# A change to a kernel

A Trainium2 kernel in raw Bass. Each change is traced through the code before it is run; then its result is given, and at the end why.

## The inputs

From the reference program:

~~~python
kernel_name = 'mk_vit_tower_postln_d1_tok_img1024_r4_6b3ebd'
~~~

The reference program's inputs, by name, type and shape:

~~~text
x: float32 [16, 3, 96, 96]
L0_tok_W_lin: float32 [256, 768]
L0_tok_b_lin: float32 [256]
L0_tok_class_token: float32 [1, 1, 256]
L0_tok_position_embeddings: float32 [1, 37, 256]
L0_attn_Wq: float32 [256, 1024]
L0_attn_Wk: float32 [256, 1024]
L0_attn_Wv: float32 [256, 512]
L0_attn_Wa: float32 [256, 8]
L0_attn_Wb: float32 [256, 8]
L0_attn_Wg: float32 [256, 512]
L0_attn_Wo: float32 [512, 256]
L0_attn_A_log: float32 [8]
L0_attn_dt_bias: float32 [8]
L0_attn_conv_q: float32 [1024, 4]
L0_attn_conv_k: float32 [1024, 4]
L0_attn_conv_v: float32 [512, 4]
L0_attn_o_norm_w: float32 [64]
L0_ffn_weight_q: int8 [256, 256]
L0_ffn_weight_scale: float32 [256]
L0_ffn_bias: float32 [256]
~~~

## The kernel

This version passes the check below. Parts that the changes do not touch are left out, as marked.

~~~python
from contextlib import ExitStack
import numpy as np
import concourse.bass as bass
from concourse import mybir
F32 = mybir.dt.float32
BF16 = mybir.dt.bfloat16
I8 = mybir.dt.int8
I32 = mybir.dt.int32
ALU = mybir.AluOpType
ACT = mybir.ActivationFunctionType
AX = mybir.AxisListType
P = 128
NSEQ, T = 16, 37
NCP = NSEQ // 2
SEAT = 64
NTOK = NSEQ * T
HSEQ = NSEQ // 2
HTOK = HSEQ * T
D = 256
DC = D // P
NF = 6
NPATCH = T - 1
HPATCH = HSEQ * NPATCH
H, KD, VD = 8, 128, 64
NPAIR = H // 2
NCH = 2 * H
KS = 4
ROWS = SEAT + T
XW = 2 * T
DROWS = 48
BETA_ROW = 32
EPS_NORM2 = 1e-12
EPS_RMS = 1e-5
EPS_LN = 1e-5
EPS_Q = 1e-6
EULER = float(np.e)
MAGIC = 12582912.0
WARM = 8
CUTS = (0, 8, 18, 28, T)
FIRST_STEP = T - 1
OUT_ROWS = ((28, T), (18, 28), (8, 18), (4, 8), (0, 4))
NDRAM = 3
NOUT = len(OUT_ROWS)
PIECES = ((0, 512), (512, NTOK))
FIRST_PIECES = ((0, HTOK), (HTOK, 512), (512, NTOK))
N_FIRST = 13 + NOUT
N_ZEROED = N_FIRST + 3
NT = 5
TAIL = NTOK - (NT - 1) * P
GROUPS = ((0, 1), (2, 3), (4,))
NG = len(GROUPS)
LN_STEPS = tuple(2 * len(g) + 1 for g in GROUPS)
Q_STEPS = tuple(len(g) + 2 for g in GROUPS)
def rows_of(n):
    return P if n < NT - 1 else TAIL
def group_of(n):
    return n // 2
def vit_layer(nc, xT, wlin, wq, wk, wv, wg, wab, wo, pos, vecs, taps, adt, onw, idn, wffn, fvec, out):
    with ExitStack() as ctx:
        def sb(name, shape, dt=F32):
            return ctx.enter_context(nc.sbuf_tensor(name, shape, dt))
        def bank2(name):
            return ctx.enter_context(nc.psum_tensor(name, [P, 2, 512], F32))
        def sem(name):
            return ctx.enter_context(nc.semaphore(name))
        def scratch(name, shape):
            return nc.dram_tensor(name, shape, F32, kind="Internal").ap()
        z_rows = scratch("z_rows", (BETA_ROW + H, NTOK))
        e_rows = scratch("e_rows", (H, 2, NCP, DROWS, XW))
        w_rows = [scratch(f"w_rows{j}", (2, hi - lo, SEAT, T)) for j, (lo, hi) in enumerate(OUT_ROWS[:NDRAM])]
        x_sb = sb("x_sb", [P, 2, NF, HPATCH])
        wlin_sb = sb("wlin_sb", [P, NF, D])
        ident = sb("ident", [P, P])
        pos_sb = sb("pos_sb", [P, DC, T])
        vec_sb = sb("vec_sb", [P, 2, DC])
        tap_sb = sb("tap_sb", [P, NPAIR * 5 * KS])
        wab_sb = sb("wab_sb", [P, DC, BETA_ROW + H])
        adt_sb = sb("adt_sb", [P, 2])
        onw_sb = sb("onw_sb", [P, 1])
        wkq_sb = sb("wkq_sb", [P, 2, NPAIR, DC, 2 * KD])
        wv_sb = sb("wv_sb", [P, NPAIR, DC, 2 * VD])
        wg_sb = sb("wg_sb", [P, NPAIR, DC, 2 * VD])
        wo_sb = sb("wo_sb", [P, NPAIR, D])
        wf8 = sb("wf8", [P, DC * D // 4], I32)
        wf = sb("wf", [P, DC, D], BF16)
        fv_sb = sb("fv_sb", [P, 2, D])
        idb16 = sb("idb16", [P, P], BF16)
        hT = sb("hT", [P, DC, NTOK])
        clsp = sb("clsp", [P, DC])
        posb = sb("posb", [P, DC, NPATCH])
        conv = [sb(f"conv{j}", [P, NTOK]) for j in range(3)]
        KQ = sb("KQ", [P, H, NSEQ, 2, T])
        squares = sb("squares", [P, H, NTOK])
        qsq = [squares[:, j, :] for j in range(H)]
        e_sb = [sb(f"e_sb{j}", [P, NCP * XW]) for j in range(3)]
        z_sb = sb("z_sb", [BETA_ROW + H, NTOK])
        za, zb, zabs, ztanh, btanh, zpos, alpha_pos, alpha_neg, alpha_row, beta = [
            sb(n, [P, T]) for n in ("za", "zb", "zabs", "ztanh", "btanh", "zpos", "alpha_pos", "alpha_neg", "alpha_row", "beta")]
        expA = sb("expA", [P, 1])
        euler = sb("euler", [P, 1])
        silu_warm = sb("silu_warm", [P, 1])
        diag = sb("diag", [P, T * T])
        dec = sb("dec", [P, T * T])
        X = sb("X", [P, T, 2, T])
        n2c, rk2, cs, nk, rn = [sb(n, [P, T]) for n in ("n2c", "rk2", "cs", "nk", "rn")]
        tmp = sb("tmp", [P, 19 * 18])
        Ls = sb("Ls", [P, T, T])
        half_c = sb("half_c", [P, 1])
        Wout = [sb(f"Wout{j}", [P, hi - lo, T]) for j, (lo, hi) in enumerate(OUT_ROWS)]
        Wt = sb("Wt", [ROWS, NCP, H, T])
        xv = [sb(f"xv{j}", [P, NTOK]) for j in range(2)]
        vdiag = sb("vdiag", [P, NPAIR * KS, P])
        vT = [sb(f"vT{j}", [P, NSEQ * SEAT]) for j in range(2)]
        Vt = wkq_sb[:, :, :, :, :].rearrange("p a b c d -> p (a b c d)").rearrange("p (q n c) -> p q n c", q=NPAIR, c=P)
        ones = sb("ones", [P, VD])
        blk = sb("blk", [P, P])
        nqe = x_sb[:, :, :, :].rearrange("p a f n -> p (a f n)")[:, 0:NPAIR * NTOK].rearrange("p (q t) -> p q t", t=NTOK)
        gateT = sb("gateT", [P, NPAIR, NTOK])
        norm_tiles = squares[:, NPAIR:2 * NPAIR, :].rearrange("p q (x t) -> p (q x) t", x=2)
        osq = [norm_tiles[:, j, :] for j in range(2)]
        rs_o = [norm_tiles[:, 2 + j, :] for j in range(6)]
        OT = squares[:, 0:NPAIR, :]
        mq_bias = sb("mq_bias", [P, 1])
        q_bias = sb("q_bias", [P, 1])
        mhalf_c = sb("mhalf_c", [P, 4])
        kq_flat = KQ[:, :, :, :, :].rearrange("p h n x t -> p (h n x t)")
        def tiles_in(j):
            return kq_flat[:, j * NT * D:(j + 1) * NT * D].rearrange("p (n d) -> p n d", d=D)
        h1, h1b, hr, f2, x2, res = [tiles_in(j) for j in range(6)]
        alpha = wlin_sb[:, :, :].rearrange("p j d -> p (j d)")[:, 0:T * T].rearrange("p (s t) -> p s t", t=T)
        wlin_flat = wlin_sb[:, :, :].rearrange("p j d -> p (j d)").bitcast(BF16)
        hq = wlin_flat[:, 0:NT * D].rearrange("p (n d) -> p n d", d=D)
        hqT = wlin_flat[:, NT * D:2 * NT * D].rearrange("p (n c t) -> p n c t", c=DC, t=P)
        st1 = sb("st1", [P, NT, 6])
        mv1 = sb("mv1", [P, NT, 2])
        rs1 = sb("rs1", [P, NT])
        amax = sb("amax", [P, NT])
        qs = sb("qs", [P, NT])
        rqs = sb("rqs", [P, NT])
        st2 = sb("st2", [P, NT, 6])
        mv2 = sb("mv2", [P, NT, 2])
        ve = sb("ve", [P, 2, NT])
        rs2 = sb("rs2", [P, NT])
        nm1 = sb("nm1", [P, NT])
        nmr = sb("nmr", [P, NT])
        warm = sb("warm", [P, 512], BF16)
        PB = [bank2(f"PB{j}") for j in range(3)]
        SC = bank2("SC")
        def flat(j):
            return PB[j][:, :, :].rearrange("p a b -> p (a b)")[:, 0:NTOK]
        BANK = [PB[j][:, x, :] for j in range(3) for x in range(2)] + [SC[:, 0, :]]
        PX = [BANK[n // 2][0:rows_of(n), n % 2 * D:n % 2 * D + D] for n in range(NT)]
        PF = PX
        PO = BANK[3:7]
        PSS = SC[:, 1, 0:HTOK]
        PQT = [PO[group_of(n)].bitcast(BF16)[:, (n % 2) * DC * P:(n % 2 + 1) * DC * P].rearrange("p (c t) -> p c t", c=DC)[:, :, 0:rows_of(n)]
               for n in range(NT)]
        small_loaded = sem("small_loaded")
        patch_loaded = [sem(f"patch_loaded{j}") for j in range(NF)]
        late_patch_loaded = [sem(f"late_patch_loaded{j}") for j in range(NF)]
        wk_loaded = [sem(f"wk_loaded{p}") for p in range(NPAIR)]
        wq_loaded = [sem(f"wq_loaded{p}") for p in range(NPAIR)]
        ident_loaded = sem("ident_loaded")
        wv_loaded = sem("wv_loaded")
        wg_loaded = sem("wg_loaded")
        tail_loaded = sem("tail_loaded")
        zeroed = sem("zeroed")
        warm_zeroed = sem("warm_zeroed")
        patch_done = sem("patch_done")
        h_step = sem("h_step")
        z_done = sem("z_done")
# ... lines 172 to 202 left out
        unit_taken = sem("unit_taken")
# ... lines 204 to 213 left out
        ss_done = sem("ss_done")
        ssn_made = sem("ssn_made")
        rsl_made = sem("rsl_made")
        rs_made = sem("rs_made")
        og_made = sem("og_made")
        ot_made = sem("ot_made")
        wo_ready = sem("wo_ready")
        ffn_weights_made = sem("ffn_weights_made")
# ... lines 222 to 242 left out
        def by_parity(x):
            return x.rearrange("p (n s t) -> p s n t", s=2, t=T)
        W_READS = 16 * 2 * NDRAM
        W_DIRECT = 16 * 2 * sum(hi - lo for lo, hi in OUT_ROWS[NDRAM:])
        block = ctx.enter_context(nc.Block())
        def steps_before(s):
            return 2 * (FIRST_STEP - s)
        def e_store(q, h, par):
            return q.dma_start(e_rows[h, par].rearrange("n s c -> s n c"),
                               e_sb[h % 3][par * SEAT:par * SEAT + DROWS, :].rearrange("s (n c) -> s n c", c=XW))
        def x_read(q, h):
            return q.dma_start(X[h:P:H, :, :, :].rearrange("p s x t -> p (s x t)"),
                               e_rows[h].rearrange("x n s c -> (x n) (s c)")[:, 0:T * XW])
        def w_store(q, j, par):
            return q.dma_start(w_rows[j][par].rearrange("s p t -> p s t"), Wout[j][par * SEAT:(par + 1) * SEAT, :, :])
        def w_read(q, j, par):
            lo, hi = OUT_ROWS[j]
            return q.dma_start(Wt[par * SEAT + lo:par * SEAT + hi, :, :, :].rearrange("s n h t -> s (n h t)"),
                               w_rows[j][par].rearrange("s p t -> s (p t)"))
        def w_row(q, j, par, s):
            to = par * SEAT + s
            return q.dma_start(Wt[to:to + 1, :, :, :].rearrange("s n h t -> s (n h t)"),
                               Wout[j][par * SEAT:(par + 1) * SEAT, s - OUT_ROWS[j][0], :])
# ... lines 266 to 302 left out
            def rows_back(j):
                sp.wait_ge(w_stored[j], 32)
                for par in range(2):
                    w_read(sp, j, par).then_inc(w_early, 16)
            def rows_direct(j):
                sp.wait_ge(wout_made[j], 1)
                for s in range(*OUT_ROWS[j]):
                    w_row(sp, j, 0, s).then_inc(w_last, 16)
# ... lines 311 to 327 left out
        def _(gp):
            gp.memset(diag[:, :], 0.0).then_inc(zeroed, 1)
            for j in range(2):
                gp.memset(vT[j][:, :].rearrange("p (n s) -> p n s", s=SEAT)[:, :, T:], 0.0).then_inc(zeroed, 1)
            gp.memset(ones[:, :], 1.0).then_inc(zeroed, 1)
            gp.memset(blk[:, :], 0.0).then_inc(zeroed, 1)
            for j in range(NOUT):
                gp.memset(Wout[j][:, :, :], 0.0).then_inc(zeroed, 1)
            gp.memset(mq_bias[:, :], -EPS_NORM2 * EPS_RMS).then_inc(zeroed, 1)
            gp.memset(q_bias[:, :], EPS_NORM2 * EPS_RMS).then_inc(zeroed, 1)
            gp.memset(mhalf_c[:, :], -0.5).then_inc(zeroed, 1)
            gp.memset(half_c[:, :], 0.5).then_inc(zeroed, 1)
# ... lines 340 to 348 left out
            def tap_diagonals():
                gp.wait_ge(ident_loaded, 16)
                gp.wait_ge(small_loaded, 16 * 5)
                for p in range(NPAIR):
                    for d in range(KS):
                        i = (p * 5 + 4) * KS + KS - 1 - d
                        gp.tensor_scalar(vdiag[:, p * KS + d, :], ident[:, :], tap_sb[:, i:i + 1], None, ALU.mult).then_inc(vdiag_made, 1)
            def square_q(h):
                gp.wait_ge(silu_done, 2 * h + 2)
                q = KQ[:, h, :, 1, :]
                gp.tensor_tensor(qsq[h].rearrange("p (n t) -> p n t", t=T), q, q, ALU.mult).then_inc(qsq_made, 1)
            def out_weights():
                gp.wait_ge(tail_loaded, 16 * 4)
                gp.tensor_scalar(wo_sb[:, :, :], wo_sb[:, :, :], onw_sb[:, 0:1], None, ALU.mult).then_inc(wo_ready, 1)
            def ffn_weights():
                gp.tensor_copy(wf[:, :, :].rearrange("p c n -> p (c n)"), wf8[:, :].bitcast(I8)).then_inc(ffn_weights_made, 1)
                gp.wait_ge(ident_loaded, 16)
                gp.tensor_copy(idb16[:, :], ident[:, :]).then_inc(ffn_weights_made, 1)
            def decays():
                gp.wait_ge(small_loaded, 16 * 5)
                gp.tensor_tensor(expA[:, :], euler[:, :], adt_sb[:, 0:1], ALU.pow).then_inc(adt_exp, 1)
                gp.wait_ge(alpha_act, 2)
                gp.tensor_scalar(ztanh[:, :], ztanh[:, :], 0.5, 0.5, ALU.mult, ALU.add).then_inc(alpha_pool, 1)
                gp.wait_ge(alpha_pool, 1)
                gp.wait_ge(adt_exp, 1)
                gp.tensor_tensor(alpha_neg[:, :], ztanh[:, :], expA[:, :].broadcast_to([P, T]), ALU.pow).then_inc(alpha_pool, 1)
                gp.wait_ge(zpos_made, 1)
                gp.tensor_tensor(alpha_pos[:, :], euler[:, :].broadcast_to([P, T]), zpos[:, :], ALU.pow).then_inc(alpha_pool, 1)
                gp.wait_ge(alpha_pool, 3)
                gp.tensor_tensor(alpha_row[:, :], alpha_neg[:, :], alpha_pos[:, :], ALU.mult).then_inc(alpha_pool, 1)
            def row_norm():
                gp.wait_ge(solve_pre, 3)
                gp.tensor_tensor(nk[:, :], n2c[:, :], half_c[:, :].broadcast_to([P, T]), ALU.pow).then_inc(nk_made, 1)
                gp.wait_ge(nk_made, 1)
                gp.tensor_tensor(rn[:, :], cs[:, :], nk[:, :], ALU.mult).then_inc(rn_made, 1)
            def row_out(j):
                lo, hi = OUT_ROWS[j]
                t0 = max(c for c in CUTS if c <= lo)
                gp.wait_ge(rn_made, 1)
                gp.wait_ge(zeroed, N_ZEROED)
                gp.wait_ge(solve_step, steps_before(lo))
                gp.tensor_tensor(Wout[j][:, :, t0:], X[:, lo:hi, 1, t0:], rn[:, lo:hi].unsqueeze(2).broadcast_to([P, hi - lo, T - t0]),
                                 ALU.mult).then_inc(wout_made[j], 1)
            gp.wait_ge(zeroed, N_ZEROED)
            gp.wait_ge(patch_done, 2 * DC)
# ... lines 394 to 403 left out
            def deviation(g, norm):
                step, rs, made = ((ln1_step, rs1, rs1_made), (ln2_step, rs2, rs2_made))[norm]
                t = slice(GROUPS[g][0], GROUPS[g][-1] + 1)
                gp.wait_ge(step[g], LN_STEPS[g])
                gp.tensor_tensor(rs[:, t], ve[:, norm, t], mhalf_c[:, 0:len(GROUPS[g])], ALU.pow).then_inc(made, 1)
            def with_bias(n):
                gp.wait_ge(h1_made, n + 1)
                r = rows_of(n)
                gp.tensor_tensor(h1b[0:r, n, :], h1[0:r, n, :], fv_sb[0:r, 1, :], ALU.add).then_inc(h1b_made, 1)
            def residual(n):
                gp.wait_ge(scaled_made, n + 1)
                gp.wait_ge(h1b_made, n + 1)
                gp.tensor_tensor(x2[:, n, :], f2[:, n, :], h1b[:, n, :], ALU.add).then_inc(x2_made[0], 1)
            deviation(0, 0)
            with_bias(0)
# ... lines 419 to 430 left out
        def _(act):
# ... lines 432 to 436 left out
            def bank_of(c):
                return flat((c + 2) % 3)
            def tap0(c):
                act.wait_ge(proj_done, c + 1)
                if c > 2:
                    act.wait_ge(silu_done, c - 2)
                i = ((c // 4) * 5 + c % 4) * KS + KS - 1
                act.activation(conv[c % 3][:, :], bank_of(c), ACT.Copy,
                               scale=tap_sb[:, i:i + 1]).then_inc(conv0_made, 1)
            def silu(c):
                act.wait_ge(tapped, 3 * c + 3)
                act.activation(KQ[:, c // 2, :, c % 2, :], conv[c % 3][:, :].rearrange("p (n t) -> p n t", t=T), ACT.Silu).then_inc(silu_done, 1)
            def copy_e(h):
                act.wait_ge(scores_done, h + 1)
                if h > 2:
                    act.wait_ge(e_stored[(h - 3) % 2], 32 * ((h - 3) // 2 + 1))
                act.activation(e_sb[h % 3][:, :].rearrange("p (b c) -> p b c", b=2), SC[:, :, 0:NCP * XW // 2], ACT.Copy).then_inc(e_copied, 1)
            def unit_bank(u):
                return flat(u % 3)
            def copy_xv(p):
                act.wait_ge(unit_done, p + 1)
                if p > 1:
                    act.wait_ge(vconv_done, p - 1)
                act.activation(xv[p % 2][:, :], unit_bank(p), ACT.Copy).then_inc(xv_copied, 1)
            def silu_v(p):
                act.wait_ge(vconv_done, p + 1)
                if p > 1:
                    act.wait_ge(vtrans_done, p - 1)
                act.activation(vT[p % 2][:, :].rearrange("p (b n s) -> p b n s", b=2, s=SEAT)[:, :, :, 0:T],
                               PB[p % 3][:, :, 0:HTOK].rearrange("p b (n t) -> p b n t", t=T), ACT.Silu).then_inc(v_silu, 1)
            def scaled_l(first, last):
                for s in range(first, last - 1, -1):
                    if s == FIRST_STEP:
                        act.wait_ge(solve_pre, 3)
                    if s + 1 in CUTS[1:]:
                        act.wait_ge(decayed, len(CUTS) - CUTS.index(s + 1))
                    act.activation(Ls[:, s, 0:s], X[:, 0:s, 0, s], ACT.Copy, scale=cs[:, s:s + 1]).then_inc(l_scaled, 1)
            def copy_vt(p):
                act.wait_ge(vtrans_done, p + 1)
                act.activation(Vt[0:ROWS, p, :, :].rearrange("p (b n) c -> p b (n c)", b=2), SC[0:ROWS, :, :], ACT.Copy).then_inc(v_copied, 1)
            def gate(p, u):
                act.wait_ge(unit_done, u + 1)
                act.activation(gateT[:, p, :], unit_bank(u), ACT.Silu).then_inc(unit_taken, 1)
            def q_floor(p, u):
                act.wait_ge(unit_done, u + 1)
                act.activation(nqe[:, p, :], unit_bank(u), ACT.Relu, bias=mq_bias[:, 0:1],
                               scale=EPS_RMS).then_inc(unit_taken, 1)
            act.wait_ge(small_loaded, 16 * 5)
            act.activation(silu_warm[:, :], adt_sb[:, 0:1], ACT.Silu)
            tap0(0)
            act.wait_ge(z_done, 1)
            act.activation(z_sb[:, :].rearrange("p (a n) -> p a n", a=2), SC[0:BETA_ROW + H, :, 0:HTOK], ACT.Copy).then_inc(z_copied, 1)
            tap0(1)
            silu(0)
# ... lines 491 to 495 left out
            act.wait_ge(z_loaded, 16 * 4)
            act.activation(zabs[:, :], za[:, :], ACT.Abs, bias=adt_sb[:, 1:2]).then_inc(zabs_made, 1)
            act.activation(btanh[:, :], zb[:, :], ACT.Tanh, scale=0.5).then_inc(alpha_act, 1)
            act.wait_ge(zabs_made, 1)
            act.activation(ztanh[:, :], zabs[:, :], ACT.Tanh, scale=0.5).then_inc(alpha_act, 1)
            silu(3)
            copy_e(0)
# ... lines 503 to 515 left out
            silu(9)
            copy_e(3)
            tap0(11)
            silu(10)
            tap0(12)
            silu(11)
            copy_e(4)
            tap0(13)
            silu(12)
            copy_e(5)
            tap0(14)
            silu(13)
            tap0(15)
            act.wait_ge(alpha_pool, 4)
            act.wait_ge(alpha_zeroed, 1)
            act.activation(alpha[:, :, 1:], alpha_row[:, 1:].unsqueeze(1).broadcast_to([P, T, T - 1]), ACT.Copy).then_inc(alpha_spread, 1)
            silu(14)
            copy_e(6)
            silu(15)
            copy_xv(0)
            copy_e(7)
            act.wait_ge(e_copied, H)
            e_store(act, H - 1, 1).then_inc(late_e_stored, 16)
            copy_xv(1)
            silu_v(0)
            copy_xv(2)
            scaled_l(FIRST_STEP, 29)
            silu_v(1)
            copy_vt(0)
            copy_xv(3)
            scaled_l(28, 20)
            silu_v(2)
            copy_vt(1)
            silu_v(3)
            copy_vt(2)
            scaled_l(19, 1)
            copy_vt(3)
            for p in range(NPAIR):
                gate(p, 4 + p)
            for p in range(NPAIR):
                q_floor(p, 8 + p)
            def square_o(i):
                act.wait_ge(o_done, i + 1)
                if i > 1:
                    act.wait_ge(ss_done, i - 1)
                for s in range(2):
                    act.activation(by_parity(osq[i % 2])[:, s], PO[(2 * i + s) % 4][:, 0:HTOK // 2].rearrange("p (n t) -> p n t", t=T),
                                   ACT.Square).then_inc(osq_made, 1)
            def log_ss(i):
                act.wait_ge(ssn_made, i + 1)
                act.activation(rs_o[i % 6], rs_o[i % 6], ACT.Ln, bias=q_bias[:, 0:1]).then_inc(rsl_made, 1)
            def inverse_root(i):
                act.wait_ge(rsl_made, i + 1)
                act.activation(rs_o[i % 6], rs_o[i % 6], ACT.Exp, scale=-0.5).then_inc(rs_made, 1)
            def norm1(n):
                act.wait_ge(nm1_made, group_of(n) + 1)
                r = rows_of(n)
                act.activation(h1[0:r, n, :], PX[n], ACT.Identity, bias=nm1[0:r, n:n + 1],
                               scale=rs1[0:r, n:n + 1]).then_inc(h1_made, 1)
            def rounded(n):
                g, r = group_of(n), rows_of(n)
                act.wait_ge(q_step[g], Q_STEPS[g])
                act.activation(hr[0:r, n, :], h1[0:r, n, :], ACT.Copy, bias=MAGIC, scale=rqs[0:r, n:n + 1]).then_inc(hr_made, 1)
            def integers(n):
                r = rows_of(n)
                act.wait_ge(hr_made, n + 1)
                act.activation(hq[0:r, n, :], hr[0:r, n, :], ACT.Copy, bias=-MAGIC).then_inc(hq_made, 1)
            def norm2(n):
                act.wait_ge(nmr_made, 1)
                act.activation(res[:, n, :], x2[:, n, :], ACT.Identity, bias=nmr[:, n:n + 1],
                               scale=rs2[:, n:n + 1]).then_inc(res_made, 1)
            for j in range(NDRAM, NOUT):
                act.wait_ge(wout_made[j], 1)
                for s in range(*OUT_ROWS[j]):
                    w_row(act, j, 1, s).then_inc(w_last, 16)
            act.activation(silu_warm[:, :], expA[:, :], ACT.Ln)
            square_o(0)
            square_o(1)
            log_ss(0)
            square_o(2)
            log_ss(1)
            square_o(3)
            log_ss(2)
            square_o(4)
            log_ss(3)
            square_o(5)
            log_ss(4)
            square_o(6)
            inverse_root(0)
            square_o(7)
            for i in range(1, 5):
                inverse_root(i)
            for i in range(5, 8):
                log_ss(i)
            for i in range(5, 8):
                inverse_root(i)
            norm1(0)
            norm1(1)
            rounded(0)
            rounded(1)
            integers(0)
            integers(1)
            norm1(2)
            norm1(3)
            norm1(4)
            rounded(2)
            rounded(3)
            integers(2)
            integers(3)
            rounded(4)
            integers(4)
            norm2(0)
            norm2(1)
        @block.vector
        def _(dve):
            dve.memset(warm[:, :], 0.0).then_inc(warm_zeroed, 1)
            dve.wait_ge(small_loaded, 16 * 5)
            for m in range(DC):
                dve.tensor_scalar(posb[:, m, :], pos_sb[:, m, 1:T], vec_sb[:, 0, m:m + 1], None, ALU.add).then_inc(h_step, 1)
            dve.tensor_tensor(clsp[:, :], vec_sb[:, 1, :], pos_sb[:, :, 0], ALU.add).then_inc(h_step, 1)
            dve.wait_ge(h_step, 3)
            hv = hT[:, :, :].rearrange("p c (n t) -> p c n t", t=T)
            for m in range(DC):
                dve.tensor_copy(hv[:, m, :, 0], clsp[:, m:m + 1].broadcast_to([P, NSEQ])).then_inc(h_step, 1)
            for half in range(2):
                for m in range(DC):
                    dve.wait_ge(patch_done, half * DC + m + 1)
                    src = PB[m][:, half, 0:HPATCH].rearrange("p (n t) -> p n t", t=NPATCH)
                    dve.tensor_tensor(hv[:, m, half * HSEQ:(half + 1) * HSEQ, 1:T], src,
                                      posb[:, m:m + 1, :].broadcast_to([P, HSEQ, NPATCH]),
                                      ALU.add).then_inc(h_step, 1)
            def conv_taps(c):
                y = conv[c % 3][:, :].rearrange("p (n t) -> p n t", t=T)
                x = flat((c + 2) % 3).rearrange("p (n t) -> p n t", t=T)
                for d in range(1, KS):
                    if d == 1:
                        dve.wait_ge(conv0_made, c + 1)
                    else:
                        dve.wait_ge(tapped, 3 * c + d - 1)
                    i = ((c // 4) * 5 + c % 4) * KS + KS - 1 - d
                    dve.scalar_tensor_tensor(y[:, :, d:], x[:, :, 0:T - d], tap_sb[:, i:i + 1], y[:, :, d:],
                                             ALU.mult, ALU.add).then_inc(tapped, 1)
            conv_taps(0)
            conv_taps(1)
            conv_taps(2)
            conv_taps(3)
            dve.wait_ge(z_loaded, 16 * 4)
            dve.tensor_scalar(zpos[:, :], za[:, :], adt_sb[:, 1:2], 0.0, ALU.add, ALU.max).then_inc(z_step, 1)
            dve.wait_ge(z_step, 1)
            dve.wait_ge(adt_exp, 1)
            dve.tensor_scalar(zpos[:, :], zpos[:, :], expA[:, 0:1], -1.0, ALU.mult, ALU.mult).then_inc(zpos_made, 1)
            conv_taps(4)
            conv_taps(5)
            conv_taps(6)
            conv_taps(7)
            dve.wait_ge(alpha_act, 1)
            dve.tensor_scalar(beta[:, :], btanh[:, :], 1.0, None, ALU.add).then_inc(beta_dve, 1)
            for c in range(8, 12):
                conv_taps(c)
# ... lines 675 to 679 left out
            dve.wait_ge(zeroed, N_ZEROED)
            dve.tensor_tensor_scan(dec[:, :], alpha[:, :, :].rearrange("p s t -> p (s t)"), diag[:, :], 0.0, ALU.mult, ALU.add).then_inc(decay_scanned, 1)
            dve.wait_ge(x_loaded, 16 * H)
            x_flat = X[:, :, :, :].rearrange("p s x t -> p (s x t)")
            dve.tensor_scalar(n2c[:, :], x_flat[:, 0:T * XW:XW + 1], EPS_NORM2, None, ALU.max).then_inc(solve_pre, 1)
            dve.wait_ge(solve_pre, 1)
            dve.reciprocal(rk2[:, :], n2c[:, :]).then_inc(solve_pre, 1)
            dve.wait_ge(solve_pre, 2)
            dve.wait_ge(beta_dve, 1)
            dve.tensor_tensor(cs[:, :], rk2[:, :], beta[:, :], ALU.mult).then_inc(solve_pre, 1)
            dve.wait_ge(decay_scanned, 1)
            def decay(b):
                lo, hi = CUTS[b], CUTS[b + 1]
                part = X[:, 0:hi, :, lo:hi]
                dve.tensor_tensor(part, part, dec[:, :].rearrange("p (s t) -> p s t", t=T)[:, 0:hi, lo:hi]
                                  .unsqueeze(2).broadcast_to([P, hi, 2, hi - lo]), ALU.mult).then_inc(decayed, 1)
            for b in range(len(CUTS) - 2, -1, -1):
                decay(b)
            def solve(s):
                rows = T - s
                if s + 1 in CUTS[1:]:
                    dve.wait_ge(decayed, len(CUTS) - CUTS.index(s + 1))
                if s < FIRST_STEP:
                    dve.wait_ge(solve_step, steps_before(s))
                dve.wait_ge(l_scaled, FIRST_STEP - s + 1)
                part = tmp[:, 0:s * rows].rearrange("p (s t) -> p s t", t=rows)
                dve.tensor_tensor(part, X[:, s:s + 1, 1, s:T].broadcast_to([P, s, rows]),
                                  Ls[:, s, 0:s].unsqueeze(2).broadcast_to([P, s, rows]), ALU.mult).then_inc(solve_step, 1)
                dve.wait_ge(solve_step, steps_before(s) + 1)
                dve.tensor_tensor(X[:, 0:s, 1, s:T], X[:, 0:s, 1, s:T], part, ALU.subtract).then_inc(solve_step, 1)
            def late_row_out(j):
                lo, hi = OUT_ROWS[j]
                dve.wait_ge(rn_made, 1)
                dve.wait_ge(zeroed, N_ZEROED)
                dve.wait_ge(solve_step, steps_before(lo))
                dve.tensor_tensor(Wout[j][:, :, :], X[:, lo:hi, 1, :], rn[:, lo:hi].unsqueeze(2).broadcast_to([P, hi - lo, T]),
                                  ALU.mult).then_inc(wout_made[j], 1)
            for s in range(FIRST_STEP, OUT_ROWS[NDRAM][0], -1):
                solve(s)
            late_row_out(NDRAM)
            for s in range(OUT_ROWS[NDRAM][0], 0, -1):
                solve(s)
            late_row_out(NDRAM + 1)
            def gated(i):
                p, half = i % NPAIR, i // NPAIR
                t = slice(half * HTOK, (half + 1) * HTOK)
                dve.wait_ge(unit_taken, p + 1)
                for s in range(2):
                    dve.wait_ge(osq_made, 2 * i + s + 1)
                    dve.tensor_tensor(by_parity(OT[:, p, t])[:, s], PO[(2 * i + s) % 4][:, 0:HTOK // 2].rearrange("p (n t) -> p n t", t=T),
                                      by_parity(gateT[:, p, t])[:, s], ALU.mult).then_inc(og_made, 1)
            def with_floor(i):
                p, half = i % NPAIR, i // NPAIR
                t = slice(half * HTOK, (half + 1) * HTOK)
                dve.wait_ge(ss_done, i + 1)
                dve.wait_ge(unit_taken, NPAIR + p + 1)
                if i > 5:
                    dve.wait_ge(ot_made, i - 5)
                dve.tensor_tensor(rs_o[i % 6], PSS, nqe[:, p, t], ALU.add).then_inc(ssn_made, 1)
            def normed(i):
                p, half = i % NPAIR, i // NPAIR
                t = slice(half * HTOK, (half + 1) * HTOK)
                dve.wait_ge(rs_made, i + 1)
                dve.wait_ge(og_made, 2 * i + 2)
                dve.tensor_tensor(OT[:, p, t], OT[:, p, t], rs_o[i % 6], ALU.mult).then_inc(ot_made, 1)
            def moments(g, norm, step):
                st, mv = ((st1, mv1), (st2, mv2))[norm]
                k = len(GROUPS[g])
                t = slice(GROUPS[g][0], GROUPS[g][-1] + 1)
                for i, n in enumerate(GROUPS[g]):
                    r = rows_of(n)
                    dve.wait_ge(step[g], i + 1)
                    dve.bn_aggr(mv[0:r, n, :], st[0:r, n, :]).then_inc(step[g], 1)
                dve.wait_ge(step[g], 2 * k)
                dve.tensor_scalar(ve[:, norm, t], mv[:, t, 1], EPS_LN, None, ALU.add).then_inc(step[g], 1)
            def bank_full(n):
                return min(n // 2 * 2 + 2, NT)
            def stats(g):
                for n in GROUPS[g]:
                    r = rows_of(n)
                    dve.wait_ge(x1_done, bank_full(n))
                    dve.bn_stats(st1[0:r, n, :], PX[n]).then_inc(ln1_step[g], 1)
                moments(g, 0, ln1_step)
            def centre(g, mv, rs, nm, made, done):
                t = slice(GROUPS[g][0], GROUPS[g][-1] + 1)
                dve.wait_ge(made, g + 1)
                dve.scalar_tensor_tensor(nm[:, t], mv[:, t, 0], -1.0, rs[:, t], ALU.mult, ALU.mult).then_inc(done, 1)
            def q_scale(g):
                t = slice(GROUPS[g][0], GROUPS[g][-1] + 1)
                for n in GROUPS[g]:
                    r = rows_of(n)
                    dve.wait_ge(h1_made, n + 1)
                    dve.tensor_reduce(amax[0:r, n:n + 1], h1[0:r, n, :], AX.X, ALU.max, apply_absolute_value=True).then_inc(q_step[g], 1)
                dve.wait_ge(q_step[g], len(GROUPS[g]))
                dve.tensor_scalar(qs[:, t], amax[:, t], EPS_Q, 1.0 / 127.0, ALU.max, ALU.mult).then_inc(q_step[g], 1)
                dve.wait_ge(q_step[g], len(GROUPS[g]) + 1)
                dve.reciprocal(rqs[:, t], qs[:, t]).then_inc(q_step[g], 1)
            def clip(g):
                for n in GROUPS[g]:
                    dve.wait_ge(qT_done, GROUPS[g][-1] + 1)
                    dve.tensor_scalar(hqT[:, n, :, 0:rows_of(n)], PQT[n], -128.0, 127.0, ALU.max, ALU.min).then_inc(hqT_made, 1)
            def scaled(g):
                for n in GROUPS[g]:
                    r = rows_of(n)
                    dve.wait_ge(ffn_done, bank_full(n))
                    dve.scalar_tensor_tensor(f2[0:r, n, :], PF[n], qs[0:r, n:n + 1], fv_sb[0:r, 0, :],
                                             ALU.mult, ALU.mult).then_inc(scaled_made, 1)
            def residuals(g):
                for n in GROUPS[g]:
                    r = rows_of(n)
                    dve.wait_ge(scaled_made, n + 1)
                    dve.wait_ge(h1b_made, n + 1)
                    dve.tensor_tensor(x2[0:r, n, :], f2[0:r, n, :], h1b[0:r, n, :], ALU.add).then_inc(x2_made[g], 1)
            def stats2(g):
                for i, n in enumerate(GROUPS[g]):
                    r = rows_of(n)
                    dve.wait_ge(x2_made[g], i + 1)
                    dve.bn_stats(st2[0:r, n, :], x2[0:r, n, :]).then_inc(ln2_step[g], 1)
                moments(g, 1, ln2_step)
            def late_norm2(g):
                dve.wait_ge(rs2_made, g + 1)
                for n in GROUPS[g]:
                    r = rows_of(n)
                    dve.tensor_scalar(res[0:r, n, :], x2[0:r, n, :], mv2[0:r, n, 0:1], rs2[0:r, n:n + 1],
                                      ALU.subtract, ALU.mult).then_inc(late_res_made, 1)
            gated(0)
            gated(1)
            with_floor(0)
            gated(2)
            with_floor(1)
            gated(3)
            with_floor(2)
            gated(4)
            with_floor(3)
            gated(5)
            with_floor(4)
            gated(6)
            with_floor(5)
            normed(0)
            gated(7)
            normed(1)
            with_floor(6)
            normed(2)
            with_floor(7)
            normed(3)
            normed(4)
            normed(5)
            stats(0)
            normed(6)
            normed(7)
            centre(0, mv1, rs1, nm1, rs1_made, nm1_made)
            q_scale(0)
            stats(1)
            stats(2)
            clip(0)
            centre(1, mv1, rs1, nm1, rs1_made, nm1_made)
            centre(2, mv1, rs1, nm1, rs1_made, nm1_made)
            scaled(0)
            q_scale(1)
            q_scale(2)
            stats2(0)
            clip(1)
            clip(2)
            centre(0, mv2, rs2, nmr, rs2_made, nmr_made)
            scaled(1)
            residuals(1)
            scaled(2)
            residuals(2)
            stats2(1)
            stats2(2)
            late_norm2(1)
            late_norm2(2)
        @block.tensor
        def _(pe):
            pe.wait_ge(warm_zeroed, 1)
            for i in range(WARM):
                pe.matmul((SC, PB[2], PB[1], PB[0])[i // 2][:, i % 2, :], warm[:, 0:P], warm[:, :], start=True, stop=True)
            for half in range(2):
                for j in range(NF):
                    if half == 0:
                        pe.wait_ge(patch_loaded[j], 32)
                    else:
                        pe.wait_ge(late_patch_loaded[j], 16)
                    for m in range(DC):
                        mm = pe.matmul(PB[m][:, half, 0:HPATCH], wlin_sb[:, j, m * P:(m + 1) * P],
                                       x_sb[:, half, j, :], start=(j == 0), stop=(j == NF - 1))
                        if j == NF - 1:
                            mm.then_inc(patch_done, 1)
            def project(c):
                p, h, x = c // 4, c // 2 % 2, c % 2
                pe.wait_ge((wk_loaded, wq_loaded)[x][p], 16)
                if c > 2:
                    pe.wait_ge(tapped, 3 * (c - 2))
                for lo, hi in FIRST_PIECES if c == 0 else PIECES:
                    if c == 0:
                        pe.wait_ge(h_step, 7 if hi == HTOK else 9)
                    for k in range(DC):
                        mm = pe.matmul(flat((c + 2) % 3)[:, lo:hi], wkq_sb[:, x, p, k, h * KD:(h + 1) * KD],
                                       hT[:, k, lo:hi], start=(k == 0), stop=(k == DC - 1))
                mm.then_inc(proj_done, 1)
            def scores(h):
                pe.wait_ge(silu_done, 2 * h + 2)
                if h == 0:
                    pe.wait_ge(z_copied, 1)
                else:
                    pe.wait_ge(e_copied, h)
                for n in range(NCP):
                    for s in range(2):
                        mm = pe.matmul(SC[s * SEAT:s * SEAT + T, n // 4, (n % 4) * XW:(n % 4 + 1) * XW], KQ[:, h, 2 * n + s, 0, :],
                                       KQ[:, h, 2 * n + s, :, :].rearrange("p x t -> p (x t)"), start=True, stop=True)
                mm.then_inc(scores_done, 1)
            def alpha_beta():
                for half in range(2):
                    for k in range(DC):
                        mm = pe.matmul(SC[0:BETA_ROW + H, half, 0:HTOK], wab_sb[:, k, :],
                                       hT[:, k, half * HTOK:(half + 1) * HTOK], start=(k == 0), stop=(k == DC - 1))
                mm.then_inc(z_done, 1)
            def unit_free(u):
                if u < 3:
                    pe.wait_ge(tapped, 3 * (NCH - 2 + u))
                elif u < 7:
                    pe.wait_ge(v_silu, u - 2)
                else:
                    pe.wait_ge(unit_taken, u - 6)
            def from_h(u, p, wt):
                unit_free(u)
                for lo, hi in PIECES:
                    for k in range(DC):
                        mm = pe.matmul(flat(u % 3)[:, lo:hi], wt[:, p, k, :], hT[:, k, lo:hi], start=(k == 0), stop=(k == DC - 1))
                mm.then_inc(unit_done, 1)
            def v_convolved(p):
                pe.wait_ge(vdiag_made, NPAIR * KS)
                pe.wait_ge(xv_copied, p + 1)
                for half in range(2):
                    t = slice(half * HTOK, (half + 1) * HTOK)
                    x = xv[p % 2][:, t].rearrange("p (n t) -> p n t", t=T)
                    y = PB[p % 3][:, half, 0:HTOK].rearrange("p (n t) -> p n t", t=T)
                    for d in range(KS):
                        mm = pe.matmul(y[:, :, d:], vdiag[:, p * KS + d, :], x[:, :, 0:T - d], start=(d == 0), stop=(d == KS - 1))
                mm.then_inc(vconv_done, 1)
            def q_norms(u, p):
                pe.wait_ge(qsq_made, 2 * p + 2)
                unit_free(u)
                for lo, hi in PIECES:
                    for h in range(2):
                        mm = pe.matmul(flat(u % 3)[h * VD:(h + 1) * VD, lo:hi], ones[:, :], qsq[2 * p + h][:, lo:hi], start=True, stop=True)
                mm.then_inc(unit_done, 1)
            def v_trans(p):
                pe.wait_ge(v_silu, p + 1)
                if p == 0:
                    pe.wait_ge(e_copied, H)
                else:
                    pe.wait_ge(v_copied, p)
                for n in range(NCP):
                    mm = pe.transpose(SC[0:ROWS, n // 4, (n % 4) * P:(n % 4 + 1) * P], vT[p % 2][:, n * P:n * P + ROWS], ident[:, :])
                mm.then_inc(vtrans_done, 1)
            pe.wait_ge(small_loaded, 16 * 5)
# ... lines 937 to 987 left out
            def keep_busy(count):
                for _ in range(count):
                    pe.matmul(PO[0], warm[:, 0:P], warm[:, :], start=True, stop=True)
            def stay_awake(count):
                for _ in range(count):
                    pe.matmul(SC[:, 1, HTOK:512], warm[:, 0:P], warm[:, 0:512 - HTOK], start=True, stop=True)
            def output(i):
                p, half = i % NPAIR, i // NPAIR
                pe.wait_ge(v_copied, NPAIR)
                pe.wait_ge(w_early, W_READS)
                pe.wait_ge(w_last, W_DIRECT)
                if i > 1:
                    pe.wait_ge(og_made, 2 * i - 2)
                for n in range(half * NCP // 2, (half + 1) * NCP // 2):
                    for s in range(2):
                        r = slice(s * SEAT, s * SEAT + T)
                        at = (n - half * NCP // 2) * T
                        for h in range(2):
                            mm = pe.matmul(PO[(2 * i + s) % 4][h * VD:(h + 1) * VD, at:at + T], Vt[r, p, n, h * VD:(h + 1) * VD],
                                           Wt[r, n, 2 * p + h, :], start=True, stop=True)
                mm.then_inc(o_done, 1)
            def square_sums(i):
                pe.wait_ge(osq_made, 2 * i + 2)
                if i > 0:
                    pe.wait_ge(ssn_made, i)
                else:
                    pe.wait_ge(v_copied, NPAIR)
                pe.matmul(PSS, blk[:, :], osq[i % 2], start=True, stop=True).then_inc(ss_done, 1)
            def out_project(i, tiles):
                p = i % NPAIR
                pe.wait_ge(wo_ready, 1)
                pe.wait_ge(ot_made, i + 1)
                for n in tiles:
                    t = slice(n * P, n * P + rows_of(n))
                    last = p == NPAIR - 1
                    mm = pe.matmul(PX[n], OT[:, p, t], wo_sb[:, p, :], start=False, stop=(last and n not in (0, 2)))
                    if last:
                        mm.then_inc(x1_done, 1)
            def q_trans(n):
                r = rows_of(n)
                pe.wait_ge(hq_made, n + 1)
                for c in range(DC):
                    mm = pe.transpose(PQT[n][:, c, :], hq[0:r, n, c * P:(c + 1) * P], idb16[0:r, 0:r])
                mm.then_inc(qT_done, 1)
            def ffn(n):
                pe.wait_ge(hqT_made, n + 1)
                for c in range(DC):
                    mm = pe.matmul(PF[n], hqT[:, n, c, 0:rows_of(n)], wf[:, c, :], start=(c == 0), stop=(c == DC - 1))
                mm.then_inc(ffn_done, 1)
            pe.wait_ge(ffn_weights_made, 2)
            for s in range(12, 1, -1):
                pe.wait_ge(solve_step, steps_before(s))
                keep_busy(3 if s > 5 else 2)
            pe.wait_ge(wout_made[NOUT - 1], 1)
            keep_busy(12)
            output(0)
            output(1)
            square_sums(0)
            output(2)
            square_sums(1)
            output(3)
            square_sums(2)
            output(4)
            square_sums(3)
            output(5)
            square_sums(4)
            output(6)
            square_sums(5)
            output(7)
            square_sums(6)
            out_project(0, (0, 1))
            square_sums(7)
            for i in range(1, NPAIR):
                out_project(i, (0, 1))
            out_project(4, (2, 3, 4))
            stay_awake(24)
            for i in range(5, 8):
                out_project(i, (2, 3))
            for i in range(5, 8):
                out_project(i, (4,))
            for g in range(NG):
                for n in GROUPS[g]:
                    q_trans(n)
                for n in GROUPS[g]:
                    ffn(n)
def by_pair(w, width):
    return w.reshape(DC, P, NPAIR, width).transpose(2, 1, 0, 3)
def kernel(**inputs):
    import concourse.bacc as bacc
    from concourse.bass_utils import run_bass_kernel_spmd as run
    a = {k: np.asarray(v) for k, v in inputs.items()}
    g = lambda n: a["L0_" + n]
    x = a["x"].reshape(NSEQ, 3, 6, 16, 6, 16).transpose(1, 3, 5, 0, 2, 4).reshape(NF, P, 2, HPATCH).transpose(2, 0, 1, 3)
    wlin = g("tok_W_lin").T.reshape(NF, P, D)
    pos = g("tok_position_embeddings")[0].T.reshape(DC, P, T).transpose(1, 0, 2)
    vecs = np.stack([g("tok_b_lin").reshape(DC, P).T, g("tok_class_token").reshape(DC, P).T], 1)
    ck = g("attn_conv_k").reshape(NPAIR, 2, KD, KS)
    cq = g("attn_conv_q").reshape(NPAIR, 2, KD, KS)
    cv = g("attn_conv_v").reshape(NPAIR, 2 * VD, KS)
    taps = np.stack([ck[:, 0], cq[:, 0], ck[:, 1], cq[:, 1], cv], 1)
    wab = np.zeros((D, BETA_ROW + H), np.float32)
    wab[:, 0:H] = g("attn_Wa")
    wab[:, BETA_ROW:] = g("attn_Wb")
    adt = np.tile(np.stack([g("attn_A_log"), g("attn_dt_bias")], 1), (NSEQ, 1))
    arrays = {
        "xT": x, "wlin": wlin,
        "wq": by_pair(g("attn_Wq"), 2 * KD), "wk": by_pair(g("attn_Wk"), 2 * KD),
        "wv": by_pair(g("attn_Wv"), 2 * VD).transpose(1, 0, 2, 3), "wg": by_pair(g("attn_Wg"), 2 * VD).transpose(1, 0, 2, 3),
        "wab": wab.reshape(DC, P, BETA_ROW + H).transpose(1, 0, 2),
        "wo": g("attn_Wo").reshape(NPAIR, P, D).transpose(1, 0, 2), "pos": pos, "vecs": vecs,
        "taps": taps.transpose(2, 0, 1, 3).reshape(P, -1),
        "adt": adt,
        "onw": np.concatenate([g("attn_o_norm_w")] * 2).reshape(P, 1),
        "idn": np.eye(P, dtype=np.float32),
        "wffn": np.ascontiguousarray(g("ffn_weight_q").T.reshape(DC, P, D).transpose(1, 0, 2)).reshape(P, DC * D).view(np.int32),
        "fvec": np.stack([g("ffn_weight_scale"), g("ffn_bias")]),
    }
    arrays = {k: np.ascontiguousarray(v) for k, v in arrays.items()}
    nc = bacc.Bacc("TRN2", target_bir_lowering=False, num_devices=1)
    args = [nc.dram_tensor(k, v.shape, mybir.dt.from_np(v.dtype), kind="ExternalInput").ap() for k, v in arrays.items()]
    out = nc.dram_tensor("out_rows", (NTOK, D), F32, kind="ExternalOutput").ap()
    vit_layer(nc, *args, out)
    r = run(nc, [arrays], core_ids=[0])
    return np.ascontiguousarray(r.results[0]["out_rows"].reshape(NSEQ, T, D))
~~~

## The check

Each version is built for the chip and then run in the instruction-level simulator with its race detector on. The run must end, and the outputs must be finite and agree with the reference within bounds. A version can fail by a data race, a semaphore race, a deadlock, NaN or inf, wrong values, a read of memory that it has not written, or a refusal by the build. The simulator fills memory that was never written with NaN and refuses most reads of bytes that still belong to an earlier tile.

## Change 1, to the kernel above

~~~diff
--- before.py
+++ after.py
@@ -117,8 +117,8 @@
         nqe = x_sb[:, :, :, :].rearrange("p a f n -> p (a f n)")[:, 0:NPAIR * NTOK].rearrange("p (q t) -> p q t", t=NTOK)
         gateT = sb("gateT", [P, NPAIR, NTOK])
         norm_tiles = squares[:, NPAIR:2 * NPAIR, :].rearrange("p q (x t) -> p (q x) t", x=2)
-        osq = [norm_tiles[:, j, :] for j in range(2)]
-        rs_o = [norm_tiles[:, 2 + j, :] for j in range(6)]
+        osq = [vT[j][:, 0:HTOK] for j in range(2)]
+        rs_o = [norm_tiles[:, j, :] for j in range(2 * NPAIR)]
         OT = squares[:, 0:NPAIR, :]
         mq_bias = sb("mq_bias", [P, 1])
         q_bias = sb("q_bias", [P, 1])
@@ -563,10 +563,10 @@
                                    ACT.Square).then_inc(osq_made, 1)
             def log_ss(i):
                 act.wait_ge(ssn_made, i + 1)
-                act.activation(rs_o[i % 6], rs_o[i % 6], ACT.Ln, bias=q_bias[:, 0:1]).then_inc(rsl_made, 1)
+                act.activation(rs_o[i], rs_o[i], ACT.Ln, bias=q_bias[:, 0:1]).then_inc(rsl_made, 1)
             def inverse_root(i):
                 act.wait_ge(rsl_made, i + 1)
-                act.activation(rs_o[i % 6], rs_o[i % 6], ACT.Exp, scale=-0.5).then_inc(rs_made, 1)
+                act.activation(rs_o[i], rs_o[i], ACT.Exp, scale=-0.5).then_inc(rs_made, 1)
             def norm1(n):
                 act.wait_ge(nm1_made, group_of(n) + 1)
                 r = rows_of(n)
@@ -601,13 +601,11 @@
             square_o(5)
             log_ss(4)
             square_o(6)
-            inverse_root(0)
+            log_ss(5)
             square_o(7)
-            for i in range(1, 5):
-                inverse_root(i)
-            for i in range(5, 8):
-                log_ss(i)
-            for i in range(5, 8):
+            log_ss(6)
+            log_ss(7)
+            for i in range(8):
                 inverse_root(i)
             norm1(0)
             norm1(1)
@@ -733,15 +731,13 @@
                 t = slice(half * HTOK, (half + 1) * HTOK)
                 dve.wait_ge(ss_done, i + 1)
                 dve.wait_ge(unit_taken, NPAIR + p + 1)
-                if i > 5:
-                    dve.wait_ge(ot_made, i - 5)
-                dve.tensor_tensor(rs_o[i % 6], PSS, nqe[:, p, t], ALU.add).then_inc(ssn_made, 1)
+                dve.tensor_tensor(rs_o[i], PSS, nqe[:, p, t], ALU.add).then_inc(ssn_made, 1)
             def normed(i):
                 p, half = i % NPAIR, i // NPAIR
                 t = slice(half * HTOK, (half + 1) * HTOK)
                 dve.wait_ge(rs_made, i + 1)
                 dve.wait_ge(og_made, 2 * i + 2)
-                dve.tensor_tensor(OT[:, p, t], OT[:, p, t], rs_o[i % 6], ALU.mult).then_inc(ot_made, 1)
+                dve.tensor_tensor(OT[:, p, t], OT[:, p, t], rs_o[i], ALU.mult).then_inc(ot_made, 1)
             def moments(g, norm, step):
                 st, mv = ((st1, mv1), (st2, mv2))[norm]
                 k = len(GROUPS[g])
@@ -815,18 +811,12 @@
             with_floor(4)
             gated(6)
             with_floor(5)
-            normed(0)
             gated(7)
-            normed(1)
             with_floor(6)
-            normed(2)
             with_floor(7)
-            normed(3)
-            normed(4)
-            normed(5)
+            for i in range(8):
+                normed(i)
             stats(0)
-            normed(6)
-            normed(7)
             centre(0, mv1, rs1, nm1, rs1_made, nm1_made)
             q_scale(0)
             stats(1)
@@ -1055,12 +1045,11 @@
             square_sums(5)
             output(7)
             square_sums(6)
-            out_project(0, (0, 1))
             square_sums(7)
-            for i in range(1, NPAIR):
+            stay_awake(16)
+            for i in range(NPAIR):
                 out_project(i, (0, 1))
             out_project(4, (2, 3, 4))
-            stay_awake(24)
             for i in range(5, 8):
                 out_project(i, (2, 3))
             for i in range(5, 8):
~~~

### Trace

1. Hunks, in order.
 - Tiles: `osq[j]` moves from `norm_tiles` 0 and 1 to `vT[j][:, 0:HTOK]`. `rs_o` grows from tiles 2..7 to tiles 0..7.
 - `log_ss` and `inverse_root`: index `i % 6` becomes `i`.
 - Scalar order: all eight Ln come before all eight Exp.
 - `with_floor`: drops `ot_made >= i - 5`. `normed`: index only.
 - Vector order: every `normed` follows `with_floor(7)`; `stats(0)` follows all of them.
 - Tensor order: `out_project(0, (0, 1))` moves after `square_sums(7)`. `stay_awake(24)` after `out_project(4, ...)` goes, and `stay_awake(16)` comes right after `square_sums(7)`. It writes `SC[:, 1, HTOK:512]`.

2. Shapes. `vT[j]` is [P, 16·64] = 1024 fp32, and 0:296 fits. `norm_tiles` holds heads 4..7 of `squares`, 4·592 = 8·296, so `2 * NPAIR` = 8 tiles exist. `by_parity(osq[i % 2])` splits 296 as 4·2·37, which is legal. No new allocation is made.

3. Does `square_o(0)` overwrite `vT` while transposes still read it? `v_trans(p)` reads `vT[p % 2]` and its last transpose raises `vtrans_done`. On the Scalar queue `copy_vt(3)` has `act.wait_ge(vtrans_done, p + 1)`, that is 4, before any `square_o`. All four transposes are complete by then. The Scalar writes of `silu_v` come before those transposes through `v_silu`. The pad memsets by `gp` in columns 37..63 and so on are ordered too: Scalar waits `wout_made[NDRAM]`, raised by `late_row_out`, which waits `zeroed, N_ZEROED`. Closed.

4. Reuse of `osq`. `square_o(2)` waits `ss_done` 1, so `square_sums(0)` has read `osq[0]`. `square_o(7)` waits `ss_done` 6, so `square_sums(5)` has read `osq[1]`. `square_sums(i)` waits `osq_made` 2i+2, so both parities are written and all 296 columns are defined. Closed.

5. New `rs_o[0]` and `rs_o[1]` cover head 4, which is `qsq[4]`. Its reader is `q_norms` for p = 2 on the Tensor queue, raising `unit_done`. `with_floor(0)` waits only `unit_taken` 5, which alone does not cover p = 2. It also waits `ss_done` 1, and `square_sums(0)` waits `osq_made` 2. Scalar reaches `square_o(0)` only after `q_floor(3, 11)`, which waits `unit_done` 12. Every `q_norms` is therefore finished, and the writes of `qsq` by `gp` preceded those. Closed.

6. Dropped `ot_made` wait. It protected the six-slot reuse: tile 6 mod 6 had to be past `normed(0)`. With eight tiles no slot is written twice by `with_floor`, so it has no remaining object as far as `rs_o` is concerned. `rs_made` still counts in order, since Exp 0..7 run in order.

7. Deadlock by hand. Scalar `log_ss(5)` now precedes `square_o(7)` and needs `ssn_made` 6. `with_floor(5)` follows `gated(6)`, which needs `osq_made` 14, given by `square_o(6)` earlier on Scalar. It also needs `ss_done` 6 from `square_sums(5)`, which needs `osq_made` 12 and `ssn_made` 5. `output(6)` in front of it needs `og_made` 10, from `gated(4)`. `output(7)` needs `og_made` 12, from `gated(5)`. `square_o(7)` then gets `o_done` 8. `gated(7)`, `with_floor(6)`, `square_sums(7)` at `ssn_made` 7, `with_floor(7)` and `log_ss(7)` at 8 all proceed. `normed(0)` needs `rs_made` 1, after all logs. `out_project(0..3)` follows `ot_made`. `stats(0)` needs `x1_done` 2, from `out_project(3, (0, 1))`, which needs only `ot_made` 4. No cycle.

8. The moved `stay_awake`. `PSS = SC[:, 1, 0:HTOK]`, and `stay_awake` writes `SC[:, 1, HTOK:512]`, 216 columns. Both lie in the second bank of `SC`, on all 128 partitions. Is the last reader of `PSS` finished before the first of the 16 matmuls? The readers are `with_floor(i)` on Vector. `square_sums(7)` waits `ssn_made` 7, which covers `with_floor(0..6)`. `with_floor(7)` starts on `ss_done` 8, raised by `square_sums(7)` itself. The next Tensor instructions are the `stay_awake` matmuls, and `stay_awake` contains no wait. `ssn_made` 8 is waited for on the Tensor queue nowhere before them.

9. Could some other edge order them? Before the change, `out_project(4, ...)` preceded `stay_awake` and waited `ot_made` 5. `normed(4)` stood behind `with_floor(7)` on Vector, so the read was over. After the change the first `ot_made` wait on Tensor is in `out_project(0, ...)`, after the 16 matmuls. The edge is lost. Vector's read of `PSS` and Tensor's writes are both released by the completion of `square_sums(7)` and run side by side: sixteen matmuls of 216 columns against a 296-column read.

10. Do disjoint columns excuse it? The Trainium skill's PSUM page says a TensorE write and a VectorE read in one bank and quadrant at once collide even at disjoint columns, raise PSUM_COLLISION, and corrupt the read. Guarding must be by bank and quadrant. The kernel itself keeps to that elsewhere with `bank_full(n)`. So this is a bank conflict that nothing orders.

11. Remaining places. The moved `out_project(0, ...)` keeps its `ot_made` 1 wait and writes `PX[0]` and `PX[1]` in `BANK[0]`, which is not a bank of `PO` or `SC`. The accumulation start for `PX` lies in lines left out and is unchanged by the diff.

12. Forecast. The buffer move, slot growth and reordering hold. The sole fault is `stay_awake(16)` against `with_floor(7)` on the second bank of `SC`; it is unordered on every schedule, and the two are released by the same event. A data race of the PSUM bank kind is expected first.

Verdict before the run: it fails with a data race (chance of passing: 6 in 100).

### Result

The version failed with a data race.

~~~text
PsumBankConflict: PSUM bank conflict (core 0): DVE READ(SC) and the earlier PE WRITE(SC) both use PSUM bank 7, partitions 0-31, and nothing orders them: the earlier instruction is PE instruction #545 and engine DVE is only synchronized with PE instructions through #529.
Prior Instruction I-1836 :  PE Matmult out=[dt.float32@SC_set+808:[[1024, 128], [1, 216]]] in=[dt.bfloat16@warm_set:[[512, 128], [1, 216]], dt.bfloat16@warm_set:[[512, 128], [1, 128]]] start_tensor_calc=True stop_tensor_calc=True tile_size=(128, 128) tile_position=(0, 0) 
Current Instruction I-991 : DVE TensorTensor wait:S[unit_taken]>=8 out=[dt.float32@squares_set+4440:[[4736, 128], [1, 296]]] in=[dt.float32@SC_set+512:[[1024, 128], [1, 296]], dt.float32@x_sb_set+2072:[[3456, 128], [1, 296]]] op=AluOpType.add  update:S[ssn_made]++1
~~~

## Trying a fix

Steps 8 and 9 found this fault. `squares_set+4440` is 2368 + 7·296, so the reader is `with_floor(7)`; `SC_set+808` is a `stay_awake` output. PE #545 lies sixteen past #529. Tensor must see `ssn_made` 8 before `stay_awake(16)`.

~~~diff
--- before.py
+++ after.py
@@ -1047,4 +1047,5 @@
             square_sums(6)
             square_sums(7)
+            pe.wait_ge(ssn_made, 2 * NPAIR)
             stay_awake(16)
             for i in range(NPAIR):
~~~

The eighth `ssn_made` increment is the completion of `with_floor(7)`, so every read of `PSS` precedes the sixteen writes. No deadlock follows: `with_floor(7)` needs `ss_done` 8, `unit_taken` 8 and earlier Vector work, all released before this wait. The eight increments are the only ones. The warming matmuls, moved buffers and new order stay. A second fault behind the first would have to rest on left-out lines, which seems unlikely. Chance of passing: 92 in 100.

The patched version passed the check.

The pass confirms that the wait on `ssn_made` 8 orders the sixteen writes behind the last `PSS` read; the patched version was not run on a chip. It cures the fault and keeps the change, giving up only the unsafe overlap. "Tensor must see `ssn_made` 8" is too strong: `ot_made` 1 would order them too, since `normed(0)` now follows `with_floor(7)`. The printed code shows no other place to mend.

## Why change 1 failed

The rule is in the Trainium skill's PSUM page: a TensorE write and a VectorE read of one bank and quadrant at the same time collide even at disjoint columns. Before the change, `out_project(4, (2, 3, 4))` stood in front of `stay_awake(24)` and waited for `ot_made` 5, and `normed(4)` stands behind `with_floor(7)` on Vector. Where the read and the writes overlap on a chip, it raises the collision error and the read mostly returns wrong data (not run).

The trace in hindsight. The forecast was right. Steps 8 to 10 decided it: no wait in `stay_awake`, the lost `ot_made` 5 edge, and the bank rule at disjoint columns.

Step 7 has one false phrase: `out_project(3, (0, 1))` "needs only `ot_made` 4". `out_project` also has `pe.wait_ge(wo_ready, 1)`. The no-cycle conclusion survives, since `wo_ready` comes from `out_weights`, unchanged.

Steps 9 and 12 are inexact where they say that one event releases both sides. Only `with_floor(7)` waits for the completion of `square_sums(7)`, through `ss_done` 8; the `stay_awake` matmuls follow it by queue order alone. The missing order is the same.

Step 5 rests partly on left-out lines for which units the `q_norms` calls use, and step 11 says so for the `PX` start. The patched version passed, which settles for the simulator the doubts of steps 3 to 7 on `osq`, `rs_o`, the dropped wait and deadlock.

To carry over. When a TensorE write moves in front of an instruction whose wait stood before it, check that every VectorE or ScalarE access to the same PSUM bank and 32-partition quadrant, read or write, is still ordered against it, directly or through other waits, even if the columns are disjoint.
